# Rework of the last group's tail: fp32r split of the weight-spreading matmuls, reordered tail on the tensor, vector and pool engines, and a reordered start-up

A Trainium2 kernel in raw Bass, reviewed for correctness before it was run.

## The reference

~~~python
import numpy as np
import jax
import jax.numpy as jnp
def _softmax(x, axis=-1):
    return jax.nn.softmax(x, axis=axis)
def _gelu(x):
    return jax.nn.gelu(x, approximate=True)
def _silu(x):
    return jax.nn.silu(x)
def _sigmoid(x):
    return jax.nn.sigmoid(x)
def _layernorm(x, axis=-1, eps=1e-05):
    m = jnp.mean(x, axis=axis, keepdims=True)
    v = jnp.var(x, axis=axis, keepdims=True)
    return (x - m) / jnp.sqrt(v + eps)
def _scatter_add(tgt, idx, src, axis=0):
    return tgt.at[idx].add(src)
def _segment_sum(src, seg, n):
    return jax.ops.segment_sum(src, seg, n)
kernel_name = 'mk_xattn_ffn_d1_seqx_r8_4324cc'
def setup_inputs(seed: int=0):
    np.random.seed(seed)
    _w = jnp.asarray
    def _rec_inputs():
        import jax
        import jax.numpy as jnp
        _rk = jax.random.key(seed)
        x = -0.0002928 + 1 * jax.random.normal(jax.random.fold_in(_rk, 1), (16, 128, 128), jnp.float32)
        _lenS = 128 - jax.random.randint(jax.random.fold_in(_rk, 7), (16,), 0, max(1, 128 // 4) + 1, jnp.int32)
        _lenS2 = 128 - jax.random.randint(jax.random.fold_in(_rk, 8), (16,), 0, max(1, 128 // 4) + 1, jnp.int32)
        _ctx_1024P = jax.random.normal(jax.random.fold_in(_rk, 11), (16, 16, 128), jnp.float32)
        _ctx_1024c = jax.random.dirichlet(jax.random.fold_in(_rk, 511), 0.3 * jnp.ones((16,), jnp.float32), (16, 128))
        _ctx_1024t = jnp.einsum('bsk,bkd->bsd', _ctx_1024c, _ctx_1024P)
        _ctx_1024t = _ctx_1024t * jax.lax.rsqrt(jnp.mean(jnp.square(_ctx_1024t)) + 1e-12) * 0.953939
        ctx_1024 = -1.39393e-06 + 0.999914 * (_ctx_1024t + 0.3 * jax.random.normal(jax.random.fold_in(_rk, 611), (16, 128, 128), jnp.float32))
        return (x, ctx_1024)
    x, ctx_1024 = _rec_inputs()
    def _L0_xattn_setup():
        import jax, jax.numpy as jnp
        import numpy as np
        import math
        H = 16
        D = 128
        DH = D // H
        A = 1000.0
        def _alibi_bias(L, dtype):
            hh = jnp.arange(1, H + 1, dtype=jnp.float32)
            m = jnp.exp(-jnp.power(5000.0, (hh - 1.0) / (H - 1.0) * 0.8))
            seq = jnp.arange(L, dtype=jnp.float32)
            dist = jnp.abs(seq[:, None] - seq[None, :])
            bias = m[:, None, None] * jax.nn.softplus(A + dist)
            return bias.astype(dtype)
        key = jax.random.key(seed)
        ks = jax.random.split(key, 11)
        B, L = (2, 256)
        s = 1.0 / math.sqrt(D)
        inp = {'q': jax.random.normal(ks[0], (B, L, D), jnp.float32), 'k': jax.random.normal(ks[1], (B, L, D), jnp.float32), 'v': jax.random.normal(ks[2], (B, L, D), jnp.float32), 'Wq': jax.random.normal(ks[3], (D, D), jnp.float32) * s, 'bq': jnp.zeros((D,), jnp.float32), 'Wk': jax.random.normal(ks[4], (D, D), jnp.float32) * s, 'bk': jnp.zeros((D,), jnp.float32), 'Wv': jax.random.normal(ks[5], (D, D), jnp.float32) * s, 'bv': jnp.zeros((D,), jnp.float32), 'Wo': jax.random.normal(ks[6], (D, D), jnp.float32) * s, 'bo': jnp.zeros((D,), jnp.float32)}
        return inp
    _L0_xattn_all = _L0_xattn_setup()
    _L0_xattn_in = {k: v for k, v in _L0_xattn_all.items() if k in ('Wq', 'bq', 'Wk', 'bk', 'Wv', 'bv', 'Wo', 'bo')}
    del _L0_xattn_all
    def _L0_ffn_setup():
        import jax, jax.numpy as jnp
        import numpy as np
        B, S, D = (2, 256, 128)
        E, K, F = (16, 2, 64)
        FS = 128
        key = jax.random.key(seed)
        ks = jax.random.split(key, 8)
        def w(k, shape, fan_in):
            return jax.random.normal(k, shape, jnp.float32) / np.sqrt(fan_in).astype(np.float32)
        return {'x': jax.random.normal(ks[0], (B, S, D), jnp.float32), 'Wr': w(ks[1], (D, E), D), 'Wg': w(ks[2], (E, D, F), D), 'Wu': w(ks[3], (E, D, F), D), 'Wd': w(ks[4], (E, F, D), F), 'Sg': w(ks[5], (D, FS), D), 'Su': w(ks[6], (D, FS), D), 'Sd': w(ks[7], (FS, D), FS)}
    _L0_ffn_all = _L0_ffn_setup()
    _L0_ffn_in = {k: v for k, v in _L0_ffn_all.items() if k in ('Wr', 'Wg', 'Wu', 'Wd', 'Sg', 'Su', 'Sd')}
    del _L0_ffn_all
    return {'x': x, 'ctx_1024': ctx_1024, 'L0_xattn_Wq': _L0_xattn_in['Wq'], 'L0_xattn_bq': _L0_xattn_in['bq'], 'L0_xattn_Wk': _L0_xattn_in['Wk'], 'L0_xattn_bk': _L0_xattn_in['bk'], 'L0_xattn_Wv': _L0_xattn_in['Wv'], 'L0_xattn_bv': _L0_xattn_in['bv'], 'L0_xattn_Wo': _L0_xattn_in['Wo'], 'L0_xattn_bo': _L0_xattn_in['bo'], 'L0_ffn_Wr': _L0_ffn_in['Wr'], 'L0_ffn_Wg': _L0_ffn_in['Wg'], 'L0_ffn_Wu': _L0_ffn_in['Wu'], 'L0_ffn_Wd': _L0_ffn_in['Wd'], 'L0_ffn_Sg': _L0_ffn_in['Sg'], 'L0_ffn_Su': _L0_ffn_in['Su'], 'L0_ffn_Sd': _L0_ffn_in['Sd']}
def reference(x, ctx_1024, L0_xattn_Wq, L0_xattn_bq, L0_xattn_Wk, L0_xattn_bk, L0_xattn_Wv, L0_xattn_bv, L0_xattn_Wo, L0_xattn_bo, L0_ffn_Wr, L0_ffn_Wg, L0_ffn_Wu, L0_ffn_Wd, L0_ffn_Sg, L0_ffn_Su, L0_ffn_Sd):
    import jax
    import jax.numpy as jnp
    def _L0_xattn_ref(q, k, v, Wq, bq, Wk, bk, Wv, bv, Wo, bo):
        import jax, jax.numpy as jnp
        import numpy as np
        import math
        H = 16
        D = 128
        DH = D // H
        A = 1000.0
        def _alibi_bias(L, dtype):
            hh = jnp.arange(1, H + 1, dtype=jnp.float32)
            m = jnp.exp(-jnp.power(5000.0, (hh - 1.0) / (H - 1.0) * 0.8))
            seq = jnp.arange(L, dtype=jnp.float32)
            dist = jnp.abs(seq[:, None] - seq[None, :])
            bias = m[:, None, None] * jax.nn.softplus(A + dist)
            return bias.astype(dtype)
        B, L, _ = q.shape
        def proj(x, W, b):
            return (x @ W.T + b).reshape(B, L, H, DH).transpose(0, 2, 1, 3)
        Q = proj(q, Wq, bq)
        K = proj(k, Wk, bk)
        V = proj(v, Wv, bv)
        scores = jnp.einsum('bhid,bhjd->bhij', Q, K) / math.sqrt(DH)
        scores = scores + _alibi_bias(L, scores.dtype)[None]
        attn = jax.nn.softmax(scores, axis=-1)
        x = jnp.einsum('bhij,bhjd->bhid', attn, V)
        x = x.transpose(0, 2, 1, 3).reshape(B, L, D)
        return x @ Wo.T + bo
    def _L0_ffn_ref(x, Wr, Wg, Wu, Wd, Sg, Su, Sd):
        import jax, jax.numpy as jnp
        import numpy as np
        B, S, D = (2, 256, 128)
        E, K, F = (16, 2, 64)
        FS = 128
        b, s, d = x.shape
        T = b * s
        xf = x.reshape(T, d)
        shared = jax.nn.silu(xf @ Sg) * (xf @ Su) @ Sd
        probs = jax.nn.softmax(xf @ Wr, axis=-1)
        topk_p, topk_i = jax.lax.top_k(probs, K)
        n_exp = Wr.shape[1]
        cw = jnp.zeros((T, n_exp), x.dtype).at[jnp.arange(T)[:, None], topk_i].add(topk_p)
        def step(acc, ew):
            wg, wu, wd, c = ew
            y = jax.nn.silu(xf @ wg) * (xf @ wu) @ wd
            return (acc + y * c[:, None], None)
        routed, _ = jax.lax.scan(step, jnp.zeros_like(xf), (Wg, Wu, Wd, cw.T))
        return (routed + shared).reshape(b, s, d)
    x = x + _L0_xattn_ref(_layernorm(x, axis=-1), ctx_1024, ctx_1024, L0_xattn_Wq, L0_xattn_bq, L0_xattn_Wk, L0_xattn_bk, L0_xattn_Wv, L0_xattn_bv, L0_xattn_Wo, L0_xattn_bo)
    x = x + _L0_ffn_ref(_layernorm(x, axis=-1), L0_ffn_Wr, L0_ffn_Wg, L0_ffn_Wu, L0_ffn_Wd, L0_ffn_Sg, L0_ffn_Su, L0_ffn_Sd)
    return x
_drawn_inputs = setup_inputs
def setup_inputs(seed=0):
    import zlib
    import numpy as np
    out = dict(_drawn_inputs(seed))
    spreads = {'L0_xattn_bq': (0.0, 0.1),
     'L0_xattn_bk': (0.0, 0.1),
     'L0_xattn_bv': (0.0, 0.1),
     'L0_xattn_bo': (0.0, 0.1)}
    factors = {}
    for name, (base, spread) in spreads.items():
        noise = np.random.default_rng([zlib.crc32(name.encode()), seed]).standard_normal(out[name].shape)
        drawn = base * np.exp(spread * noise) if base else spread * noise
        out[name] = jnp.asarray(drawn.astype(out[name].dtype))
    for name, factor in factors.items():
        out[name] = (out[name] * factor).astype(out[name].dtype)
    return out
~~~

## The kernel before

This version passed the check below.

Parts that the change does not touch are left out, as marked.

~~~python
from contextlib import ExitStack
import numpy as np
import concourse.bass as bass
from concourse import mybir
F32 = mybir.dt.float32
F32R = mybir.dt.float32r
F16 = mybir.dt.float16
BF16 = mybir.dt.bfloat16
ALU = mybir.AluOpType
ACT = mybir.ActivationFunctionType
AX_X = mybir.AxisListType.X
P = 128
H, DH = 16, 8
HG = 4
NHG = H // HG
NB = 2
T = NB * P
E, FE = 16, 64
NCH = E * FE // P + 1
SHARED = NCH - 1
PAIRS = SHARED // 2
EPS = 1e-5
BIAS_A = 1000.0
BIAS_SCALE = 16384.0
SPLIT_SLOPES = 7
SMALL_SLOPES = 4
SROWS = 4 * DH
ZROWS = 96
AROWS = ZROWS + 2
# ... lines 30 to 40 left out
def xattn_moe_kernel(nc, x, ctxT, wqkvoT, bqk, bv, bo, wgT, wuT, wd, wr, c_ident, c_dist, c_select, out):
    NG = x.shape[1] // NB
# ... lines 43 to 48 left out
    with stack:
        def sb(name, shape, dt=F32):
            return stack.enter_context(nc.sbuf_tensor(name, shape, dt))
        def psum(name, shape):
            return stack.enter_context(nc.psum_tensor(name, shape, F32))
        def sem(name):
            return stack.enter_context(nc.semaphore(name))
# ... lines 56 to 78 left out
        stacks_sb = sb("stacks_sb", [AROWS, H, 2, T], F16)
        qs, ks = stacks_sb[:, :, 0], stacks_sb[:, :, 1]
        v_aug = sb("v_aug", [P, NB, 2, 4, 32])
        nmax = sb("nmax", [P, NB, H])
# ... lines 83 to 85 left out
        pv_sb = sb("pv_sb", [P, 4 * P])
        rden = sb("rden", [P, 4, 4])
        attn, attnT = sb("attn", [P, P]), sb("attnT", [P, P])
        xb = sb("xb", [P, NB, P])
        stats2, mv2 = sb("stats2", [P, NB, 6]), sb("mv2", [P, NB, 2])
        ve2, rstd2 = sb("ve2", [P, NB]), sb("rstd2", [P, NB])
        x2n = sb("x2n", [P, NB, P])
        x2_hi, x2_lo = sb("x2_hi", [P, T], F32R), sb("x2_lo", [P, T], F32R)
        lmax, lsh, le = sb("lmax", [P, NB]), sb("lsh", [P, NB, E]), sb("le", [P, NB, E])
        lsum, lrec = sb("lsum", [P, NB]), sb("lrec", [P, NB])
        pr = sb("pr", [P, NB, E + 8])
        top8, drop8 = sb("top8", [P, NB, 8]), sb("drop8", [P, NB, 8])
        rest = sb("rest", [P, NB, E + 8])
        cw = sb("cw", [P, NB, E])
        cwT = sb("cwT", [E, T])
        crep = sb("crep", [P, NCH - 1, T])
        th, tg = sb("th", [P, 2, T]), sb("tg", [P, 2, T])
        hid = sb("hid", [P, NCH, T])
        carrier, pool_carrier = sb("carrier", [P, 1]), sb("pool_carrier", [P, 2])
        cw_dram = nc.dram_tensor("cw_dram", [NG, E, T], F32, kind="Internal").ap()
        ps_s = [psum("ps_s0", [P, 512]), psum("ps_s1", [P, 512])]
        ps_st = [psum("ps_st0", [P, 512]), psum("ps_st1", [P, 512])]
        ps_pv = psum("ps_pv", [P, 512])
        ps_up = [psum("ps_up0", [P, 2, T]), psum("ps_up1", [P, 2, T])]
        ps_m = psum("ps_m", [P, 512])
        ps_nm = ps_pv[0:2 * H, T:T + P // 2].bitcast(F16)
        ps_qk, ps_v = ps_st[1], ps_s[1][:, 0:T]
        ps_x2T, ps_lg, ps_cwT = ps_st[0][:, 0:T], ps_st[0][:, T:T + NB * E], ps_pv[0:E, 0:T]
        ps_xT = ps_st[0][:, T:2 * T]
        ps_dn, ps_aT, ps_o = ps_m[:, 0:T], ps_m[:, T:T + P], ps_m[:, T + P:2 * T]
        ps_spread = [bank[:, i * T:(i + 1) * T] for bank in (ps_s[0], ps_s[1], ps_st[1], ps_st[0]) for i in range(2)]
        s_x, s_wqkvo, s_small, s_const, s_wexp = (sem(n) for n in ("s_x", "s_wqkvo", "s_small", "s_const", "s_wexp"))
        s_ctx, s_stack, s_cwd, s_crep, s_out = (sem(n) for n in ("s_ctx", "s_stack", "s_cwd", "s_crep", "s_out"))
        s_nm = [sem("s_nm0"), sem("s_nm1")]
        pool_setup, dve_setup, act_setup = sem("pool_setup"), sem("dve_setup"), sem("act_setup")
        xT_mm, qk_mm, v_mm, s_mm, nm_mm, st_mm, pv_mm, pvT_mm, aT_mm, o_mm, x2T_mm, lg_mm, cwT_mm, up_mm, dn_mm = (
            sem(n) for n in ("xT_mm", "qk_mm", "v_mm", "s_mm", "nm_mm", "st_mm", "pv_mm", "pvT_mm", "aT_mm", "o_mm",
                             "x2T_mm", "lg_mm", "cwT_mm", "up_mm", "dn_mm"))
        xT_sb, qkhi_sb, nm_sb, exp_sb, pvev_sb, aT_sb, x2hi_sb, lexp_sb, cwT_sb, tanh_sb = (
            sem(n) for n in ("xT_sb", "qkhi_sb", "nm_sb", "exp_sb", "pvev_sb", "aT_sb", "x2hi_sb", "lexp_sb", "cwT_sb",
                             "tanh_sb"))
        st1_sb, mv1_sb, xn_sb, qklo_sb, v_sb, max_sb, nh_sb, ns_sb, rden_sb, attn_sb, x1_sb, st2_sb, mv2_sb, x2n_sb = (
            sem(n) for n in ("st1_sb", "mv1_sb", "xn_sb", "qklo_sb", "v_sb", "max_sb", "nh_sb", "ns_sb", "rden_sb",
                             "attn_sb", "x1_sb", "st2_sb", "mv2_sb", "x2n_sb"))
        x2lo_sb, lmax_sb, lsh_sb, route_sb, cw_sb, tg_sb, hid_sb, y_sb = (
            sem(n) for n in ("x2lo_sb", "lmax_sb", "lsh_sb", "route_sb", "cw_sb", "tg_sb", "hid_sb", "y_sb"))
        ve1_sb, rstd1_sb, xb_sb, ve2_sb, rstd2_sb, hc_sb, pairs_sb, ctx_sb = (
            sem(n) for n in ("ve1_sb", "rstd1_sb", "xb_sb", "ve2_sb", "rstd2_sb", "hc_sb", "pairs_sb", "ctx_sb"))
        own = sem("pool_own")
        s_select, spread_mm, hw_sb = sem("s_select"), sem("spread_mm"), sem("hw_sb")
        first_pairs = sem("first_pairs")
        stack_pads = sem("stack_pads")
        ROUTE = 6
        def run_steps(eng, step):
            step(0, 1, 2, 3)
            with eng.Fori(0, (NG - 4) // 2) as turn:
                for k in range(1, 3):
                    step(*(turn * 2 + (k + i) for i in range(4)))
            step(NG - 3, NG - 2, NG - 1, None)
            step(NG - 2, NG - 1, None, None)
        block = stack.enter_context(nc.Block())
        @block.sync
        def _(sp):
            def stacks(p):
                if at_start(p):
# ... lines 151 to 153 left out
                for t in range(4):
                    sp.dma_start(stacks_sb[DH * t:DH * (t + 1)].rearrange("d h k t -> d h (k t)"),
                                 qk_parts[:, t].rearrange("p k t -> p (k t)")).then_inc(s_stack, 16)
            def shift_rows(a, b):
                sp.wait_ge(nm_sb, 2 * a + b + 1)
                sp.dma_start(qs[ZROWS:AROWS, :, b * P:(b + 1) * P], nmT[:, b, :]).then_inc(s_nm[b], 16)
            def spread_weights(f):
                if not at_start(f):
                    sp.wait_ge(hc_sb, PAIRS * f)
                sp.wait_ge(cwT_sb, f + 1)
                sp.dma_start(cw_dram[f], cwT[:]).then_inc(s_cwd, 16)
                sp.wait_ge(s_cwd, 16 * f + 16)
                for odd in range(2):
                    src = bass.AP(cw_dram.tensor, f * (E * T) + odd * T, [[0, FE], [2 * T, E // 2], [1, T]])
                    sp.dma_start(crep[FE * odd:FE * (odd + 1), :, :], src).then_inc(s_crep, 16)
            def store(f):
                sp.wait_ge(y_sb, f + 1)
                sp.dma_start(out[:, bass.ds(f * NB, NB), :], x1_all[:, bass.ds(f * NB, NB), :]).then_inc(s_out, 16)
            def step(f, a, p, q):
                if a is not None:
                    shift_rows(a, 0)
# ... lines 175 to 194 left out
            store(NG - 1)
            sp.wait_ge(s_out, 16 * NG)
        @block.tensor
        def _(pe):
            mm = nc.tensor.matmul
            def project_x(p):
# ... lines 201 to 205 left out
                last.then_inc(xT_mm, 1)
            def project_q(p):
                pe.wait_ge(xT_sb, p + 1)
                if at_start(p):
                    pe.wait_ge(dve_setup, 2)
                    pe.wait_ge(s_wqkvo, 32)
                mm(ps_qk[:, 0:T], wT[:, 0, :], xnT[:], start=True, stop=True)
            def project_k(p):
                if at_start(p):
                    pe.wait_ge(s_ctx, 16)
                elif isinstance(p, int) and p == 2:
                    pe.wait_ge(s_ctx, 32)
                mm(ps_qk[:, T:2 * T], wT[:, 1, :], ctx_all[:, bass.ds(p * T, T)], start=True, stop=True).then_inc(qk_mm, 1)
            def project_v(p):
                pe.wait_ge(ctx_sb, p + 1)
                if not at_start(p):
                    pe.wait_ge(max_sb, 2 * NHG * p)
                for b in range(NB):
                    last = mm(ps_v[:, b * P:(b + 1) * P], ctx_g[:, b * P:(b + 1) * P], wT[:, 2, :], start=True, stop=True)
                last.then_inc(v_mm, 1)
            def scores(a, b, g):
                bank, n = ps_s[g % 2], 2 * NHG * a + NHG * b + g
                if b == 0 and g == 0:
                    pe.wait_ge(s_stack, 64 * a + 64)
                    if at_start(a):
                        pe.wait_ge(act_setup, 1)
                        pe.wait_ge(own, 8)
                        pe.wait_ge(stack_pads, 1)
                elif b == 0 and g == 1:
                    pe.wait_ge(v_sb, a + 1)
                else:
                    pe.wait_ge(max_sb, n - 1)
                if g == 0:
                    mm(bank[:], dist16[:], slope_hi[:, 0:HG, :], start=True, stop=False, skip_group_check=True)
                for h in range(HG * g, HG * g + HG):
                    o = (h - HG * g) * P
                    last = mm(bank[:, o:o + P], qs[0:ZROWS, h, b * P:(b + 1) * P], ks[0:ZROWS, h, b * P:(b + 1) * P],
                              start=(g > 0), stop=True, skip_group_check=True)
                last.then_inc(s_mm, 1)
            def shift_T(a, b):
                pe.wait_ge(ns_sb, 2 * a + b + 1)
                if b == 1:
                    pe.wait_ge(nm_sb, 2 * a + 1)
                nc.tensor.transpose(ps_nm, nsplit[:, b, :, :].rearrange("p s h -> p (s h)"), ident16[:]).then_inc(nm_mm, 1)
            def scores_T(a, b, g, f=None, p=None):
                bank = ps_st[g % 2]
                if f is not None:
                    pe.wait_ge(lsh_sb, f + 1)
                if p is not None:
                    pe.wait_ge(qklo_sb, 2 * p + 2)
                if at_start(a) and b == 0:
                    if g >= 2:
                        pe.wait_ge(exp_sb, g - 1)
                else:
                    pe.wait_ge(exp_sb, 2 * NHG * a + NHG * b + g - 1)
                if g == 0:
                    pe.wait_ge(s_nm[b], 16 * a + 16)
                    if at_start(a):
                        pe.wait_ge(act_setup, 2)
                        pe.wait_ge(stack_pads, 2)
                h0, first = HG * g, True
                n_split = min(max(SPLIT_SLOPES - h0, 0), HG)
                n_small = min(max(SPLIT_SLOPES + SMALL_SLOPES - h0, 0), HG) - n_split
                if n_split:
                    for part in (slope_hi, slope_lo):
                        mm(bank[:, 0:n_split * P], dist16[:], part[:, h0:h0 + n_split, :], start=first, stop=False,
                           skip_group_check=True)
                        first = False
                if n_small:
                    j = h0 + n_split - SPLIT_SLOPES
                    mm(bank[:, n_split * P:(n_split + n_small) * P], dist16[:], slope_small[:, j:j + n_small, :],
                       start=first, stop=False, skip_group_check=True)
                    first = False
                for h in range(h0, h0 + HG):
                    o = (h - h0) * P
                    last = mm(bank[:, o:o + P], ks[:, h, b * P:(b + 1) * P], qs[:, h, b * P:(b + 1) * P],
                              start=first, stop=True, skip_group_check=True)
                    first = False
                last.then_inc(st_mm, 1)
            def weigh_values(a, b, f=None):
# ... lines 286 to 289 left out
                if f is not None:
                    pe.wait_ge(cwT_sb, f + 1)
                if not (at_start(a) and b == 0):
                    pe.wait_ge(attn_sb, 2 * a + b)
# ... lines 294 to 312 left out
            def project_out(a, b):
                pe.wait_ge(aT_sb, 2 * a + b + 1)
                mm(ps_o, attnT[:], wT[:, 3, :], start=True, stop=True).then_inc(o_mm, 1)
            def expert_in_T(f):
                pe.wait_ge(x2n_sb, NB * f + NB)
# ... lines 318 to 325 left out
            def weights_T(f, a):
# ... lines 327 to 329 left out
                for b in range(NB):
                    last = nc.tensor.transpose(ps_cwT[:, b * P:(b + 1) * P], cw[:, b, :], ident[:])
                last.then_inc(cwT_mm, 1)
            def up(f, c):
                if c == 0:
                    pe.wait_ge(x2hi_sb, f + 1)
# ... lines 336 to 338 left out
                if not (at_start(f) and c < 2):
                    pe.wait_ge(hid_sb, NCH * f + max(c - 1, 0))
                gate_up = ((wg_hi, wg_lo), (wu_hi, wu_lo))
                for k, weights in enumerate(gate_up):
# ... lines 343 to 349 left out
                last.then_inc(up_mm, 1)
            def down(f, chunks, out_product=None, weighted_sb=None):
                for c in chunks:
                    if c == 0:
                        if at_start(f):
                            pe.wait_ge(pool_setup, 1)
                        elif out_product is None:
                            pe.wait_ge(y_sb, f)
                        if out_product is not None:
                            pe.wait_ge(x1_sb, 2 * out_product + 2)
                    if c == SHARED:
                        pe.wait_ge(hid_sb, NCH * f + NCH)
                    elif weighted_sb is not None:
                        pe.wait_ge(weighted_sb, c + 1)
                    elif c % 2 == 0:
                        pe.wait_ge(hc_sb, PAIRS * f + c // 2 + 1)
                    for b in range(NB):
                        last = mm(ps_dn[:, b * P:(b + 1) * P], hid[:, c, b * P:(b + 1) * P], wd_sb[:, c, :],
                                  start=(c == 0 and b == 0), stop=(c == SHARED), skip_group_check=True)
                    last.then_inc(dn_mm, 1)
            def step(f, a, p, q):
                fs, as_, ps, qs_ = f is not None, a is not None, p is not None, q is not None
                def late_down(*chunks):
                    if fs and not at_start(f): down(f - 1, chunks, f)
                if as_: scores(a, 0, 0)
                if as_: scores(a, 0, 1)
                late_down(0, 1)
                if ps: project_q(p)
                if as_: scores(a, 0, 2)
                if fs: expert_in_T(f)
                if ps: project_k(p)
                if as_: scores(a, 0, 3)
                late_down(2)
                if fs: up(f, 0)
                if as_: scores(a, 1, 0)
                if fs: up(f, 1)
                if as_:
                    scores(a, 1, 1)
                    shift_T(a, 0)
                if fs: router(f)
                late_down(3)
                if as_: scores(a, 1, 2)
                if fs: up(f, 2)
                late_down(4)
                if as_: scores(a, 1, 3)
                if fs: up(f, 3)
                late_down(5)
                if as_: scores_T(a, 0, 0, f=f)
# ... lines 398 to 417 left out
                if as_:
                    scores_T(a, 1, 3)
                    attention_T(a, 0, f)
                if fs: up(f, 7)
                if as_:
                    weigh_values(a, 1)
                    project_out(a, 0)
                if ps: project_v(p)
                if as_: values_T(a, 1)
                if fs: up(f, 8)
                if as_:
                    attention_T(a, 1, f)
                if qs_: project_x(q)
                if as_: project_out(a, 1)
            step(None, None, None, 0)
            step(None, None, 0, 1)
            step(None, 0, 1, 2)
            run_steps(pe, step)
            f = NG - 1
            def spread(*chunks):
                for c in chunks:
                    mm(ps_spread[c], select[:, c, :], cwT[:], start=True, stop=True).then_inc(spread_mm, 1)
            down(f - 1, (0, 1), f)
            expert_in_T(f)
            up(f, 0)
            router(f)
            up(f, 1)
            down(f - 1, (2,))
            up(f, 2)
            down(f - 1, (3,))
            up(f, 3)
            down(f - 1, (4, 5))
            weights_T(f, None)
            down(f - 1, (6,))
            pe.wait_ge(cwT_sb, f + 1)
            pe.wait_ge(s_select, 16)
            spread(0, 1)
            up(f, 4)
            down(f - 1, (7, 8))
            spread(2, 3)
            up(f, 5)
            down(f, (0,), weighted_sb=hw_sb)
            spread(4, 5)
            up(f, 6)
            down(f, (1,), weighted_sb=hw_sb)
            spread(6, 7)
            up(f, 7)
            down(f, (2,), weighted_sb=hw_sb)
            up(f, 8)
            down(f, range(3, NCH), weighted_sb=hw_sb)
        @block.scalar
        def _(act):
            fn = nc.scalar.activation
            def x_T(p):
                act.wait_ge(xT_mm, p + 1)
                fn(xnT[:], ps_xT, ACT.Copy).then_inc(xT_sb, 1)
            def qk_high(p):
                act.wait_ge(qk_mm, p + 1)
                if at_start(p):
                    act.wait_ge(dve_setup, 2)
                else:
                    act.wait_ge(s_stack, 64 * p)
                for k in range(2):
                    fn(qk_parts[:, 0, k, :], ps_qk[:, k * T:(k + 1) * T], ACT.Identity, bias=bqk_sb[:, k:k + 1]).then_inc(qkhi_sb, 1)
            def shift_copy(a, b):
                act.wait_ge(nm_mm, 2 * a + b + 1)
                if not at_start(a):
                    act.wait_ge(s_nm[b], 16 * a)
                fn(nmT[:, b, :], ps_nm, ACT.Copy).then_inc(nm_sb, 1)
            def exponential(a, b, g):
                act.wait_ge(st_mm, 2 * NHG * a + NHG * b + g + 1)
                if g == 0 and not at_start(a):
                    act.wait_ge(pv_mm, 2 * a + b - 1)
                fn(probs[:, b, g * HG * P:(g + 1) * HG * P], ps_st[g % 2][:], ACT.Exp).then_inc(exp_sb, 1)
            def values_copy(a, b):
                act.wait_ge(pv_mm, 2 * a + b + 1)
                if not (at_start(a) and b == 0):
                    act.wait_ge(pvT_mm, 2 * a + b)
                fn(pv_sb[:], ps_pv[:], ACT.Copy).then_inc(pvev_sb, 1)
            def attention_copy(a, b):
                act.wait_ge(aT_mm, 2 * a + b + 1)
                if not (at_start(a) and b == 0):
                    act.wait_ge(o_mm, 2 * a + b)
                fn(attnT[:], ps_aT, ACT.Copy).then_inc(aT_sb, 1)
            def x2_high(f):
                act.wait_ge(x2T_mm, f + 1)
                if not at_start(f):
                    act.wait_ge(up_mm, NCH * f)
                fn(x2_hi[:], ps_x2T, ACT.Copy).then_inc(x2hi_sb, 1)
            def router_exp(f):
                act.wait_ge(lsh_sb, f + 1)
                if not at_start(f):
                    act.wait_ge(route_sb, ROUTE * f)
                fn(le[:], lsh[:], ACT.Exp).then_inc(lexp_sb, 1)
            def weights_copy(f):
                act.wait_ge(cwT_mm, f + 1)
                if not at_start(f):
                    act.wait_ge(s_cwd, 16 * f)
                fn(cwT[:], ps_cwT, ACT.Copy).then_inc(cwT_sb, 1)
            def tanh(f, c):
                act.wait_ge(up_mm, NCH * f + c + 1)
                if not (at_start(f) and c < 2):
                    act.wait_ge(tg_sb, NCH * f + max(c - 1, 0))
                fn(th[:, c % 2, :], ps_up[c % 2][:, 0, :], ACT.Tanh, scale=0.5).then_inc(tanh_sb, 1)
            def step(f, a, p, q):
                fs, as_, ps, qs_ = f is not None, a is not None, p is not None, q is not None
                if fs: x2_high(f)
# ... lines 525 to 564 left out
            act.dma_start(wd_sb[:], wd).then_inc(s_wexp, 16)
            act.dma_start(select[:], c_select).then_inc(s_select, 16)
            act.wait_ge(s_const, 32)
            step(None, None, None, 0)
            for h in range(SPLIT_SLOPES):
                last = fn(slope_hi[:, h, :], ident[:], ACT.Copy, scale=float(m_hi[h]))
            last.then_inc(act_setup, 1)
            step(None, None, 0, 1)
            for h in range(SPLIT_SLOPES):
                fn(slope_lo[:, h, :], ident[:], ACT.Copy, scale=float(m_lo[h]))
            for j in range(SMALL_SLOPES):
                last = fn(slope_small[:, j, :], ident[:], ACT.Copy, scale=float(m[SPLIT_SLOPES + j]))
            last.then_inc(act_setup, 1)
            act.wait_ge(s_wexp, 64)
            fn(wg_hi[:], wg_sb[:], ACT.Copy).then_inc(act_setup, 1)
            fn(wu_hi[:], wu_sb[:], ACT.Copy).then_inc(act_setup, 1)
            fn(wr_hi[:], wr_sb[:], ACT.Copy).then_inc(act_setup, 1)
            step(None, 0, 1, 2)
            run_steps(act, step)
            f = NG - 1
            x2_high(f)
            tanh(f, 0)
            router_exp(f)
            tanh(f, 1)
            tanh(f, 2)
            tanh(f, 3)
            weights_copy(f)
            for c in range(4, NCH):
                tanh(f, c)
        @block.vector
        def _(dve):
            v = nc.vector
            def carry_wait():
                v.memset(carrier[:], 0.0)
            def norm1_stats(p):
                if at_start(p):
                    dve.wait_ge(s_x, 16)
                elif isinstance(p, int) and p == 2:
                    dve.wait_ge(s_x, 32)
                for b in range(NB):
                    v.bn_stats(stats1[:, b, :], x_all[:, p * NB + b, :]).then_inc(st1_sb, 1)
            def norm1_mean(p):
# ... lines 607 to 621 left out
            def qk_low(p, k):
# ... lines 623 to 625 left out
                v.scalar_tensor_tensor(out=qk_parts[:, 1, k, :], in0=ps_qk[:, k * T:(k + 1) * T], scalar=bqk_sb[:, k:k + 1],
                                       in1=qk_parts[:, 0, k, :], op0=ALU.add, op1=ALU.subtract).then_inc(qklo_sb, 1)
            def pair_first_parts():
                dve.wait_ge(qklo_sb, 2)
# ... lines 630 to 645 left out
            def row_max(a, b, g):
                dve.wait_ge(s_mm, 2 * NHG * a + NHG * b + g + 1)
                v.tensor_reduce(nmax[:, b, HG * g:HG * g + HG], ps_s[g % 2][:].rearrange("p (h j) -> p h j", h=HG), AX_X, ALU.max,
                                negate=True).then_inc(max_sb, 1)
            def max_high(a, b):
                dve.wait_ge(max_sb, 2 * NHG * a + NHG * (b + 1))
                v.tensor_copy(nsplit[:, b, 0, :], nmax[:, b, :]).then_inc(nh_sb, 1)
            def max_low(a, b):
                dve.wait_ge(nh_sb, 2 * a + b + 1)
                v.tensor_tensor(nsplit[:, b, 1, :], nmax[:, b, :], nsplit[:, b, 0, :], ALU.subtract).then_inc(ns_sb, 1)
            def row_sums(a, b):
                dve.wait_ge(pvT_mm, 2 * a + b + 1)
# ... lines 658 to 684 left out
            def norm2(a, b):
# ... lines 686 to 689 left out
                v.tensor_scalar(x2n[:, b, :], x1_all[:, a * NB + b, :], mv2[:, b, 0:1], rstd2[:, b:b + 1],
                                ALU.subtract, ALU.mult).then_inc(x2n_sb, 1)
            def x2_low(f):
                dve.wait_ge(x2hi_sb, f + 1)
                if not at_start(f):
                    dve.wait_ge(up_mm, NCH * f)
                v.tensor_tensor(x2_lo[:], ps_x2T, x2_hi[:].bitcast(F32), ALU.subtract).then_inc(x2lo_sb, 1)
            logits = ps_lg.rearrange("p (b e) -> p b e", b=NB)
            def router_max(f):
                dve.wait_ge(lg_mm, f + 1)
                v.tensor_reduce(lmax[:], logits, AX_X, ALU.max).then_inc(lmax_sb, 1)
            def router_shift(f):
                if not at_start(f):
                    dve.wait_ge(lexp_sb, f)
                dve.wait_ge(lmax_sb, f + 1)
                v.tensor_tensor(lsh[:], logits, lmax[:].unsqueeze(2).to_broadcast([P, NB, E]), ALU.subtract).then_inc(lsh_sb, 1)
            def route(f, i):
                if i == 0:
# ... lines 708 to 726 left out
                else:
                    if not at_start(f):
                        dve.wait_ge(cwT_mm, f)
                    v.tensor_tensor(cw[:], pr[:, :, 0:E], rest[:, :, 0:E], ALU.subtract).then_inc(cw_sb, 1)
                    return
                last.then_inc(route_sb, 1)
            def gate(f, c):
                dve.wait_ge(tanh_sb, NCH * f + c + 1)
                v.scalar_tensor_tensor(out=tg[:, c % 2, :], in0=th[:, c % 2, :], scalar=1.0, in1=ps_up[c % 2][:, 0, :],
                                       op0=ALU.add, op1=ALU.mult).then_inc(tg_sb, 1)
            def hidden(f, c):
                dve.wait_ge(tg_sb, NCH * f + c + 1)
                v.tensor_tensor(hid[:, c, :], tg[:, c % 2, :], ps_up[c % 2][:, 1, :], ALU.mult).then_inc(hid_sb, 1)
            def residual2(f):
                dve.wait_ge(dn_mm, NCH * f + NCH)
                x1 = x1_all[:, bass.ds(f * NB, NB), :]
                v.tensor_tensor(x1, ps_dn.rearrange("p (b d) -> p b d", b=NB), x1, ALU.add).then_inc(y_sb, 1)
            def weights_low():
                dve.wait_ge(act_setup, 5)
                v.tensor_tensor(wg_lo[:], wg_sb[:], wg_hi[:].bitcast(F32), ALU.subtract).then_inc(dve_setup, 1)
                v.tensor_tensor(wu_lo[:], wu_sb[:], wu_hi[:].bitcast(F32), ALU.subtract).then_inc(dve_setup, 1)
                v.tensor_tensor(wr_lo[:], wr_sb[:], wr_hi[:].bitcast(F32), ALU.subtract).then_inc(dve_setup, 1)
            def step(f, a, p, q):
                fs, as_, ps, qs_ = f is not None, a is not None, p is not None, q is not None
                late = fs and not at_start(f)
# ... lines 752 to 806 left out
                if fs:
                    gate(f, 6)
                    hidden(f, 6)
                if fs: gate(f, 7)
                if as_: residual1(a, 0)
                if fs: hidden(f, 7)
                if as_:
                    norm2_stats(a, 0)
                    row_sums(a, 1)
                    norm2_mean(a, 0)
                    normalise(a, 1)
                if ps: values(p)
                if as_:
                    norm2(a, 0)
                    residual1(a, 1)
                    norm2_stats(a, 1)
                    norm2_mean(a, 1)
            v.memset(stacks_sb[2 * SROWS:ZROWS].bitcast(F32), 0.0).then_inc(stack_pads, 1)
            dve.wait_ge(s_wqkvo, 32)
            v.tensor_scalar(wT[:, 0, :], wT[:, 0, :], q_scale, None, ALU.mult).then_inc(dve_setup, 1)
            v.tensor_scalar(bqk_sb[:, 0:1], bqk_sb[:, 0:1], q_scale, None, ALU.mult).then_inc(dve_setup, 1)
            step(None, None, None, 0)
            step(None, None, 0, 1)
            v.memset(ks[ZROWS:AROWS].bitcast(F32), two_ones).then_inc(stack_pads, 1)
            step(None, 0, 1, 2)
            run_steps(dve, step)
            f = NG - 1
            def weigh_chunk(c):
                dve.wait_ge(spread_mm, c + 1)
                dve.wait_ge(hid_sb, NCH * f + c + 1)
                v.tensor_tensor(hid[:, c, :], hid[:, c, :], ps_spread[c], ALU.mult).then_inc(hw_sb, 1)
            gate(f - 1, 8)
            norm2(f, 1)
            hidden(f - 1, 8)
            x2_low(f)
            gate(f, 0)
            router_max(f)
            hidden(f, 0)
            router_shift(f)
            gate(f, 1)
            route(f, 0)
            hidden(f, 1)
            for i in range(1, 4):
                route(f, i)
            gate(f, 2)
            route(f, 4)
            hidden(f, 2)
            route(f, 5)
            route(f, 6)
            gate(f, 3)
            hidden(f, 3)
            gate(f, 4)
            hidden(f, 4)
            weigh_chunk(0)
            residual2(f - 1)
            gate(f, 5)
            hidden(f, 5)
            weigh_chunk(1)
            gate(f, 6)
            weigh_chunk(2)
            hidden(f, 6)
            weigh_chunk(3)
            gate(f, 7)
            weigh_chunk(4)
            hidden(f, 7)
            weigh_chunk(5)
            gate(f, 8)
            weigh_chunk(6)
            hidden(f, 8)
            weigh_chunk(7)
            residual2(f)
        @block.gpsimd
        def _(pool):
# ... lines 880 to 916 left out
            def pair_parts(p):
# ... lines 918 to 922 left out
                for i in range(2):
                    g.tensor_copy(qk_parts[:, 2 + i, 0, :], qk_parts[:, 1 - i, 0, :]).then_inc(pairs_sb, 1)
            def weigh_experts(f, pair):
                if pair == 0:
                    pool.wait_ge(s_crep, 32 * f + 32)
                pool.wait_ge(hid_sb, NCH * f + 2 * pair + 2)
                h2, c2 = hid[:, 2 * pair:2 * pair + 2, :], crep[:, 2 * pair:2 * pair + 2, :]
                g.tensor_tensor(h2, h2, c2, ALU.mult).then_inc(hc_sb, 1)
            def step(f, a, p, q):
                if f is not None and not at_start(f):
                    for pair in range(1, PAIRS):
                        weigh_experts(f - 1, pair)
                if p is not None and not at_start(p):
                    pair_parts(p)
                if q is not None:
                    inverse_deviation1(q)
                if a is not None:
                    add_bo(a)
                if p is not None:
                    copy_ctx(p)
                if f is not None:
                    weigh_experts(f, 0)
                if a is not None:
                    inverse_deviation2(a, 0)
                    inverse_deviation2(a, 1)
            g.memset(neg_half[:], -0.5).then_inc(own, 1)
            g.memset(eps_sb[:], EPS).then_inc(own, 1)
            g.memset(v_aug[:], 1.0).then_inc(own, 1)
            g.memset(pr[:, :, E:], -1.0).then_inc(own, 1)
            g.memset(drop8[:], -1.0).then_inc(own, 1)
            pool.wait_ge(own, 5)
            g.memset(v_aug[:, :, 1, :, DH:3 * DH], 0.0).then_inc(own, 1)
            pool.wait_ge(own, 6)
            g.memset(stacks_sb[SROWS:2 * SROWS].bitcast(F32), 0.0).then_inc(own, 1)
            pool.wait_ge(own, 7)
            step(None, None, None, 0)
            pool.wait_ge(s_const, 32)
            pool.wait_ge(rstd1_sb, 1)
            g.tensor_copy(ident16[:], ident[:]).then_inc(own, 1)
            pool.wait_ge(own, 8)
            step(None, None, 0, 1)
            step(None, 0, 1, 2)
            pool.wait_ge(rstd2_sb, 2)
            pool.wait_ge(s_wexp, 64)
            g.tensor_scalar(wd_sb[:], wd_sb[:], 0.5, None, ALU.mult).then_inc(pool_setup, 1)
            pool.wait_ge(pool_setup, 1)
            run_steps(pool, step)
            for pair in range(1, PAIRS):
                weigh_experts(NG - 2, pair)
def kernel(x, ctx_1024, L0_xattn_Wq, L0_xattn_bq, L0_xattn_Wk, L0_xattn_bk, L0_xattn_Wv, L0_xattn_bv, L0_xattn_Wo,
           L0_xattn_bo, L0_ffn_Wr, L0_ffn_Wg, L0_ffn_Wu, L0_ffn_Wd, L0_ffn_Sg, L0_ffn_Su, L0_ffn_Sd):
    import numpy as np
    import concourse.bacc as bacc
    from concourse.bass_utils import run_bass_kernel_spmd
    def rows(a):
        return np.ascontiguousarray(a)
    def by_dim(w):
        return np.asarray(w).reshape(H, DH, -1).transpose(2, 1, 0).reshape(P, P)
    x, ctx = np.asarray(x), np.asarray(ctx_1024)
    B = x.shape[0]
    arrays = {
        "x": rows(x.transpose(1, 0, 2)),
        "ctxT": rows(ctx.transpose(2, 0, 1).reshape(P, B * P)),
        "wqkvoT": rows(np.stack([by_dim(L0_xattn_Wq), by_dim(L0_xattn_Wk), np.asarray(L0_xattn_Wv).T,
# ... lines 987 to 989 left out
        "wgT": rows(np.concatenate([np.asarray(L0_ffn_Wg).transpose(1, 0, 2).reshape(P, E * FE), np.asarray(L0_ffn_Sg)],
                                   axis=1).reshape(P, NCH, P)),
        "wuT": rows(np.concatenate([np.asarray(L0_ffn_Wu).transpose(1, 0, 2).reshape(P, E * FE), np.asarray(L0_ffn_Su)],
                                   axis=1).reshape(P, NCH, P)),
# ... lines 994 to 999 left out
    aps = {n: nc.dram_tensor(f"in_{n}", a.shape, mybir.dt.from_np(a.dtype), kind="ExternalInput").ap()
           for n, a in arrays.items()}
    out = nc.dram_tensor("out_y", (P, B, P), F32, kind="ExternalOutput").ap()
# ... lines 1003 to 1006 left out
~~~

## The change

The change shortens both ends of the pipeline. In the tail, the routing weights are split into `cwT_hi` and `cwT_lo` in fp32r, so each spread onto 128 partitions is two fp32r matmuls instead of one fp32 matmul. The remaining `down`, `up` and `spread` calls are reordered so that PE waits less, and Pool weighs pairs 1 and 2 of group 6 earlier. At start-up the padding memset is cut in two, the first layer norm runs before the weight scaling, and the second group's Q/K projections move behind the first four score groups.

~~~diff
--- before.py
+++ after.py
@@ -97,8 +97,10 @@
         top8, drop8 = sb("top8", [P, NB, 8]), sb("drop8", [P, NB, 8])
         rest = sb("rest", [P, NB, E + 8])
         cw = sb("cw", [P, NB, E])
         cwT = sb("cwT", [E, T])
+        select_r = sb("select_r", [E, SHARED, P], F32R)
+        cwT_hi, cwT_lo = sb("cwT_hi", [E, T], F32R), sb("cwT_lo", [E, T], F32R)
         crep = sb("crep", [P, NCH - 1, T])
         th, tg = sb("th", [P, 2, T]), sb("tg", [P, 2, T])
         hid = sb("hid", [P, NCH, T])
         carrier, pool_carrier = sb("carrier", [P, 1]), sb("pool_carrier", [P, 2])
@@ -131,9 +133,10 @@
             sem(n) for n in ("x2lo_sb", "lmax_sb", "lsh_sb", "route_sb", "cw_sb", "tg_sb", "hid_sb", "y_sb"))
         ve1_sb, rstd1_sb, xb_sb, ve2_sb, rstd2_sb, hc_sb, pairs_sb, ctx_sb = (
             sem(n) for n in ("ve1_sb", "rstd1_sb", "xb_sb", "ve2_sb", "rstd2_sb", "hc_sb", "pairs_sb", "ctx_sb"))
         own = sem("pool_own")
-        s_select, spread_mm, hw_sb = sem("s_select"), sem("spread_mm"), sem("hw_sb")
+        s_select, select_sb, cwTlo_sb, spread_mm, hw_sb = (
+            sem(n) for n in ("s_select", "select_sb", "cwTlo_sb", "spread_mm", "hw_sb"))
         first_pairs = sem("first_pairs")
         stack_pads = sem("stack_pads")
         ROUTE = 6
         def run_steps(eng, step):
@@ -229,9 +232,9 @@
                     pe.wait_ge(s_stack, 64 * a + 64)
                     if at_start(a):
                         pe.wait_ge(act_setup, 1)
                         pe.wait_ge(own, 8)
-                        pe.wait_ge(stack_pads, 1)
+                        pe.wait_ge(stack_pads, 2)
                 elif b == 0 and g == 1:
                     pe.wait_ge(v_sb, a + 1)
                 else:
                     pe.wait_ge(max_sb, n - 1)
@@ -261,9 +264,9 @@
                 if g == 0:
                     pe.wait_ge(s_nm[b], 16 * a + 16)
                     if at_start(a):
                         pe.wait_ge(act_setup, 2)
-                        pe.wait_ge(stack_pads, 2)
+                        pe.wait_ge(stack_pads, 3)
                 h0, first = HG * g, True
                 n_split = min(max(SPLIT_SLOPES - h0, 0), HG)
                 n_small = min(max(SPLIT_SLOPES + SMALL_SLOPES - h0, 0), HG) - n_split
                 if n_split:
@@ -373,13 +376,16 @@
                     if fs and not at_start(f): down(f - 1, chunks, f)
                 if as_: scores(a, 0, 0)
                 if as_: scores(a, 0, 1)
                 late_down(0, 1)
-                if ps: project_q(p)
+                if ps and fs: project_q(p)
                 if as_: scores(a, 0, 2)
                 if fs: expert_in_T(f)
-                if ps: project_k(p)
+                if ps and fs: project_k(p)
                 if as_: scores(a, 0, 3)
+                if ps and not fs:
+                    project_q(p)
+                    project_k(p)
                 late_down(2)
                 if fs: up(f, 0)
                 if as_: scores(a, 1, 0)
                 if fs: up(f, 1)
@@ -435,37 +441,39 @@
             run_steps(pe, step)
             f = NG - 1
             def spread(*chunks):
                 for c in chunks:
-                    mm(ps_spread[c], select[:, c, :], cwT[:], start=True, stop=True).then_inc(spread_mm, 1)
-            down(f - 1, (0, 1), f)
+                    mm(ps_spread[c], select_r[:, c, :], cwT_hi[:], start=True, stop=False, skip_group_check=True)
+                    mm(ps_spread[c], select_r[:, c, :], cwT_lo[:], start=False, stop=True,
+                       skip_group_check=True).then_inc(spread_mm, 1)
+            down(f - 1, (0, 1, 2, 3), f)
             expert_in_T(f)
+            down(f - 1, (4,))
             up(f, 0)
             router(f)
             up(f, 1)
-            down(f - 1, (2,))
+            down(f - 1, (5,))
             up(f, 2)
-            down(f - 1, (3,))
+            down(f - 1, (6,))
             up(f, 3)
-            down(f - 1, (4, 5))
             weights_T(f, None)
-            down(f - 1, (6,))
+            up(f, 4)
+            down(f - 1, (7,))
             pe.wait_ge(cwT_sb, f + 1)
-            pe.wait_ge(s_select, 16)
+            pe.wait_ge(cwTlo_sb, 1)
+            pe.wait_ge(select_sb, 1)
             spread(0, 1)
-            up(f, 4)
-            down(f - 1, (7, 8))
+            up(f, 5)
+            down(f - 1, (8,))
             spread(2, 3)
-            up(f, 5)
+            up(f, 6)
+            spread(4, 5)
             down(f, (0,), weighted_sb=hw_sb)
-            spread(4, 5)
-            up(f, 6)
+            up(f, 7)
+            spread(6, 7)
             down(f, (1,), weighted_sb=hw_sb)
-            spread(6, 7)
-            up(f, 7)
-            down(f, (2,), weighted_sb=hw_sb)
             up(f, 8)
-            down(f, range(3, NCH), weighted_sb=hw_sb)
+            down(f, range(2, NCH), weighted_sb=hw_sb)
         @block.scalar
         def _(act):
             fn = nc.scalar.activation
             def x_T(p):
@@ -581,15 +589,18 @@
             fn(wr_hi[:], wr_sb[:], ACT.Copy).then_inc(act_setup, 1)
             step(None, 0, 1, 2)
             run_steps(act, step)
             f = NG - 1
+            act.wait_ge(s_select, 16)
+            fn(select_r[:], select[:], ACT.Copy).then_inc(select_sb, 1)
             x2_high(f)
             tanh(f, 0)
             router_exp(f)
             tanh(f, 1)
             tanh(f, 2)
             tanh(f, 3)
-            weights_copy(f)
+            act.wait_ge(cwT_mm, f + 1)
+            fn(cwT_hi[:], ps_cwT, ACT.Copy).then_inc(cwT_sb, 1)
             for c in range(4, NCH):
                 tanh(f, c)
         @block.vector
         def _(dve):
@@ -820,13 +831,14 @@
                     norm2(a, 0)
                     residual1(a, 1)
                     norm2_stats(a, 1)
                     norm2_mean(a, 1)
-            v.memset(stacks_sb[2 * SROWS:ZROWS].bitcast(F32), 0.0).then_inc(stack_pads, 1)
+            v.memset(stacks_sb[2 * SROWS:ZROWS, 0:H // 2].bitcast(F32), 0.0).then_inc(stack_pads, 1)
+            step(None, None, None, 0)
             dve.wait_ge(s_wqkvo, 32)
             v.tensor_scalar(wT[:, 0, :], wT[:, 0, :], q_scale, None, ALU.mult).then_inc(dve_setup, 1)
             v.tensor_scalar(bqk_sb[:, 0:1], bqk_sb[:, 0:1], q_scale, None, ALU.mult).then_inc(dve_setup, 1)
-            step(None, None, None, 0)
+            v.memset(stacks_sb[2 * SROWS:ZROWS, H // 2:].bitcast(F32), 0.0).then_inc(stack_pads, 1)
             step(None, None, 0, 1)
             v.memset(ks[ZROWS:AROWS].bitcast(F32), two_ones).then_inc(stack_pads, 1)
             step(None, 0, 1, 2)
             run_steps(dve, step)
@@ -854,13 +866,15 @@
             route(f, 5)
             route(f, 6)
             gate(f, 3)
             hidden(f, 3)
+            dve.wait_ge(cwT_sb, f + 1)
+            v.tensor_tensor(cwT_lo[:], ps_cwT, cwT_hi[:].bitcast(F32), ALU.subtract).then_inc(cwTlo_sb, 1)
             gate(f, 4)
             hidden(f, 4)
             weigh_chunk(0)
+            gate(f, 5)
             residual2(f - 1)
-            gate(f, 5)
             hidden(f, 5)
             weigh_chunk(1)
             gate(f, 6)
             weigh_chunk(2)
@@ -943,8 +957,11 @@
                 if f is not None:
                     weigh_experts(f, 0)
                 if a is not None:
                     inverse_deviation2(a, 0)
+                    if p is None:
+                        for pair in range(1, PAIRS - 1):
+                            weigh_experts(f, pair)
                     inverse_deviation2(a, 1)
             g.memset(neg_half[:], -0.5).then_inc(own, 1)
             g.memset(eps_sb[:], EPS).then_inc(own, 1)
             g.memset(v_aug[:], 1.0).then_inc(own, 1)
@@ -966,10 +983,9 @@
             pool.wait_ge(s_wexp, 64)
             g.tensor_scalar(wd_sb[:], wd_sb[:], 0.5, None, ALU.mult).then_inc(pool_setup, 1)
             pool.wait_ge(pool_setup, 1)
             run_steps(pool, step)
-            for pair in range(1, PAIRS):
-                weigh_experts(NG - 2, pair)
+            weigh_experts(NG - 2, PAIRS - 1)
 def kernel(x, ctx_1024, L0_xattn_Wq, L0_xattn_bq, L0_xattn_Wk, L0_xattn_bk, L0_xattn_Wv, L0_xattn_bv, L0_xattn_Wo,
            L0_xattn_bo, L0_ffn_Wr, L0_ffn_Wg, L0_ffn_Wu, L0_ffn_Wd, L0_ffn_Sg, L0_ffn_Su, L0_ffn_Sd):
     import numpy as np
     import concourse.bacc as bacc
~~~

## The check

The check is the build for the chip, then a run in the instruction-level simulator with its race detector on. The run must end, and the outputs must be finite and agree with the reference within bounds. The ways it can end:

A. it passes
B. a data race: two accesses to the same memory (SBUF, PSUM or DRAM) that nothing orders, a PSUM bank conflict among them
C. a semaphore race: a wait that different increments can meet, or an increment or clear that is not ordered with a wait and can change what the wait sees
D. deadlock or hang: instructions wait on each other for ever, whether the build finds the cycle, the simulator stops, or the run times out
E. NaN or inf turns up in an output or on the way
F. wrong values: finite, but they differ from the reference by more than the check allows
G. a read of memory that was never written or still holds another tile's data, or an access out of bounds
H. the build refuses the kernel: no space, an operand or instruction that the hardware rules do not allow, or a check of the builder such as low-precision accumulation
I. the chip stops the program with an error

## The review, before the run

Sizes: NG = 8, T = 256, NCH = 9, PAIRS = 4, and the tail has f = 7. Each of the eight PSUM tensors fills one bank.

**Spread banks (least trust).** `ps_spread` puts two chunks in each bank: chunks 0 and 1 are the halves of `ps_s[0]`. DVE reads chunk c after `dve.wait_ge(spread_mm, c + 1)`, which covers chunk c but, for even c, not its neighbour. What matters is whether the neighbour's matmul is also ordered before the read.

- Old order: `spread(0, 1)` came before `up(f, 4)`. DVE reaches `weigh_chunk(0)` after `hidden(f, 4)`, which follows `gate(f, 4)`, `tanh(f, 4)` and `up_mm`. Both spreads were therefore complete.
- New order: `up(f, 4)`, `down(f - 1, (7,))`, three waits, `spread(0, 1)`, `up(f, 5)`. DVE still runs `hidden(f, 4)` then `weigh_chunk(0)`, but `up(f, 4)` now says nothing about the spreads.
- The waits left before that read are `spread_mm >= 1` and `hid_sb >= 64`. Neither covers the two matmuls of chunk 1, which write `ps_s[0][:, 256:512]` while DVE may read `ps_s[0][:, 0:256]`. The bytes differ, but the bank and all four quadrants are the same.
- The Trainium skill's PSUM page makes a TensorE write beside a VectorE read in one bank and quadrant a collision, even at disjoint columns.
- Later pairs are safe. Chunk 1 is read after `gate(f, 5)`, and `up(f, 5)` follows both spreads. Chunk 2 follows `gate(f, 6)`, chunk 4 `gate(f, 7)` and chunk 6 `gate(f, 8)`; each matching `up` comes after its pair.
- Timing may hide it: DVE runs a gate and a hidden after `cwT_lo`, while PE issues four short matmuls. That is not an ordering.
- The kernel elsewhere guards by bank: `down` waits for `x1_sb` although `ps_o` and `ps_dn` are disjoint columns of `ps_m`.

**`cwT_hi` / `cwT_lo`.** ACT copies `ps_cwT` after `cwT_mm >= 8`. DVE subtracts after `cwT_sb >= 8`. PE waits for `cwT_sb`, `cwTlo_sb` and `select_sb`. Nothing writes `ps_pv` afterwards. The fp32r pattern matches `x2_hi`/`x2_lo`, and the hi/lo sum keeps precision. Each accumulation group closes before the next `start=True` in its bank.

**Tail deadlock.** `up(f, 4)` needs `hid_sb >= 66`, which is `hidden(7, 2)`. `cwT_lo` comes before `gate(f, 4)` on DVE and needs PE only through `weights_T(f, None)`, so the `cwTlo_sb` wait closes no cycle. `residual2(6)` needs `dn_mm >= 63`; `down(f - 1, (8,))` follows `up(f, 5)`, which `gate(f, 5)` also needs. `down(f, (0,))` needs `y_sb >= 7` and `hw_sb >= 1`, both reachable.

**`hid` reuse.** Every `up(7, c)` still follows `down(6, c)` on PE, so `hidden(7, c)` cannot overwrite a chunk still being read.

**Pool.** `p is None` with `a` set happens only in `step(6, 7, None, None)`. Pairs 1 and 2 run there and pair 3 after the loop, so `hc_sb` still reaches 28 in order. Their waits (`hid_sb` 58 and 60) are met before DVE needs `inverse_deviation2(7, 1)`.

**Pads.** DVE makes three increments of `stack_pads` in program order. The 96-row reads wait for 2 and the 98-row reads for 3. The memsets cover heads 0–7 and 8–15.

**Start-up.** The first DVE step does not need `dve_setup`; `project_q` still waits for 2. Moving `project_k` behind `scores(0, 0, 3)` adds a dependence on `row_max(0, 0, 1)`. It is safe unless `qk_low(1, ...)` precedes that on DVE; those lines are not shown, but that order is unlikely.

**Space and shapes.** The new tiles add 6 KiB per partition; the visible tiles leave ample room. `select_r` is `[16, 8, 128]` and matches its use as a stationary operand.

Chances: A 22%, B 66%, C 2%, D 4%, E 1%, F 2%, G 1%, H 2%, I 0%.

Forecast: B.

## The result

The version failed with a data race.

~~~text
PsumBankConflict: PSUM bank conflict (core 0): DVE READ(ps_s0) and the earlier PE WRITE(ps_s0) both use PSUM bank 0, partitions 0-31, and nothing orders them: the earlier instruction is PE instruction #1528 and engine DVE is only synchronized with PE instructions through #1526. Two engines may not access one 2048-byte PSUM bank within the same 32-partition quadrant at the same time, reads included and whether or not their bytes overlap (here partitions 0-127 on PE and 0-127 on DVE): the bank is one single-ported RAM per partition and the hardware does not arbitrate. On trn2 the NEFF runs to completion and NRT reports TRAINIUM_NC_ERROR_TYPE_PSUM_COLLISION (NRT_EXEC_COMPLETED_WITH_ERR, code 1004), a colliding read can return corrupted data and a colliding Activation or DVE write is mostly dropped; measured for every pairing of a PE write, an Activation read or write and a DVE read or write in one block, clean across quadrants and across banks. Order the two with a semaphore wait, or put them on different banks. (neuron-cc's scheduler fences such pairs, in a pass concourse does not run; Tile serializes the accesses to each PSUM bank.)
Prior Instruction I-1919 :  PE Matmult out=[dt.float32@ps_s0_set+256:[[512, 128], [1, 256]]] in=[dt.float32r@cwT_lo_set:[[256, 16], [1, 256]], dt.float32r@select_r_set+128:[[1024, 16], [1, 128]]] start_tensor_calc=False stop_tensor_calc=True tile_size=(32, 128) tile_position=(0, 0)  update:S[spread_mm]++1
Current Instruction I-3752 : DVE TensorTensor wait:S[hid_sb]>=64 out=[dt.float32@hid_set:[[2304, 128], [1, 256]]] in=[dt.float32@hid_set:[[2304, 128], [1, 256]], dt.float32@ps_s0_set:[[512, 128], [1, 256]]] op=AluOpType.mult  update:S[hw_sb]++1
~~~

## The repair

A later version passed the same check. Against the failing version:

~~~diff
--- before.py
+++ after.py
@@ -437,20 +437,20 @@
                 if as_: project_out(a, 1)
             step(None, None, None, 0)
             step(None, None, 0, 1)
             step(None, 0, 1, 2)
             run_steps(pe, step)
             f = NG - 1
             def spread(*chunks):
                 for c in chunks:
                     mm(ps_spread[c], select_r[:, c, :], cwT_hi[:], start=True, stop=False, skip_group_check=True)
-                    mm(ps_spread[c], select_r[:, c, :], cwT_lo[:], start=False, stop=True,
-                       skip_group_check=True).then_inc(spread_mm, 1)
+                    last = mm(ps_spread[c], select_r[:, c, :], cwT_lo[:], start=False, stop=True, skip_group_check=True)
+                last.then_inc(spread_mm, 1)
             down(f - 1, (0, 1, 2, 3), f)
             expert_in_T(f)
             down(f - 1, (4,))
             up(f, 0)
             router(f)
             up(f, 1)
             down(f - 1, (5,))
             up(f, 2)
             down(f - 1, (6,))
@@ -838,19 +838,19 @@
             v.tensor_scalar(wT[:, 0, :], wT[:, 0, :], q_scale, None, ALU.mult).then_inc(dve_setup, 1)
             v.tensor_scalar(bqk_sb[:, 0:1], bqk_sb[:, 0:1], q_scale, None, ALU.mult).then_inc(dve_setup, 1)
             v.memset(stacks_sb[2 * SROWS:ZROWS, H // 2:].bitcast(F32), 0.0).then_inc(stack_pads, 1)
             step(None, None, 0, 1)
             v.memset(ks[ZROWS:AROWS].bitcast(F32), two_ones).then_inc(stack_pads, 1)
             step(None, 0, 1, 2)
             run_steps(dve, step)
             f = NG - 1
             def weigh_chunk(c):
-                dve.wait_ge(spread_mm, c + 1)
+                dve.wait_ge(spread_mm, c // 2 + 1)
                 dve.wait_ge(hid_sb, NCH * f + c + 1)
                 v.tensor_tensor(hid[:, c, :], hid[:, c, :], ps_spread[c], ALU.mult).then_inc(hw_sb, 1)
             gate(f - 1, 8)
             norm2(f, 1)
             hidden(f - 1, 8)
             x2_low(f)
             gate(f, 0)
             router_max(f)
             hidden(f, 0)
~~~

## Which parts matter

Each of these was run through the same check:

- only the part of the repair at lines 446 to 447 (from `mm(ps_spread[c], select_r[:, c, :], cwT_lo[:], start=False, stop=True,`) of the failing version: deadlocked ("DeadlockException: Deadlock detected! / simulate(): machine quiescent with 40 timeline(s) still parked — deadlock: /   core 0 I-1977: parked on DeviceAcquire { device: Engine { engine: PE, component: WAIT_STAGE }, role: OTHER, parts: DeviceParts { mask: 65535, mode: 0 } }")
- only the part of the repair at lines 847 to 847 (from `dve.wait_ge(spread_mm, c + 1)`) of the failing version: failed with a data race, as before

## Why

**The fault.** `ps_spread` puts two chunks in each bank. Chunks 0 and 1 are columns 0–255 and 256–511 of `ps_s[0]`. DVE reads chunk c after `dve.wait_ge(spread_mm, c + 1)`, and each chunk raises `spread_mm` once. Of the spread matmuls, `weigh_chunk(0)` therefore waits only for chunk 0's, although chunk 1's matmuls write the same bank.

The version before had the same wait. There PE issued `spread(0, 1)` and then `up(f, 4)`. DVE reaches `weigh_chunk(0)` only after `gate(f, 4)`, which waits for `tanh(f, 4)`, which waits for `up(f, 4)`. Matmuls complete in program order, so both spreads were finished. The order was borrowed from an unrelated instruction.

The change moves `up(f, 4)` ahead of `spread(0, 1)` and leaves DVE's sequence at `gate(f, 4)`, `hidden(f, 4)`, `weigh_chunk(0)`. `gate(f, 4)` now proves nothing about the spreads. The added waits on `cwT_sb` and `cwTlo_sb` do not order DVE after chunk 1 either.

**The message.** The DVE instruction waits for `hid_sb` at 64 = 9·7 + 0 + 1 and reads `ps_s0` from offset 0, so it is `weigh_chunk(0)`. The PE instruction writes `ps_s0_set+256` from `cwT_lo` and `select_r_set+128`, so it is the second matmul of chunk 1. `spread(0, 1)` issues four matmuls in a row. If #1528 is the fourth, #1526 is chunk 0's second, the one whose increment meets `spread_mm` 1. DVE is synchronised exactly that far.

The later pairs are still covered by a following `up`:
- chunk 2 is read after `gate(f, 6)`;
- chunk 4 is read after `gate(f, 7)`;
- chunk 6 is read after `gate(f, 8)`.

**The repair.** The increment moves to the last matmul of each `spread` call, so one count means that a whole bank is finished. Four calls give four increments, and the wait becomes `c // 2 + 1`, from 1 to 4. Both chunks of a bank now wait for the bank's last write. This adds the missing edge. It is a cure and does not merely silence the check.

Neither half works alone.

- **The wait alone.** Chunk 0 still waits for 1, and 1 is still met by chunk 0 alone. That run failed with the race as before.
- **The increment alone.** The waits still climb to 8 while only four increments exist. On DVE, `weigh_chunk(3)` is met by the fourth. Later in DVE's order, `weigh_chunk(4)` waits for 5, which nothing ever supplies. On PE all four `spread` calls and `up(f, 8)` lie behind. The last call, `down(f, range(2, NCH), weighted_sb=hw_sb)`, passes chunks 2 and 3 and then waits at chunk 4 for `hw_sb` 5, which `weigh_chunk(4)` would raise. PE waits for DVE, and DVE waits for a count that does not exist. That run deadlocked. The printed line does not tie I-1977 to a particular statement.

The fp32r split, pad memsets, start-up order, Pool reordering and moved `residual2` stay as they were in the version that passed, so none of them needed repair to pass this check.

**Smaller repairs, not run.** Changing only DVE's wait to `2 * (c // 2) + 2` should give the same order with the old increments. Moving `up(f, 4)` back behind `spread(0, 1)` should also restore the edge, but leaves it implicit.

The evidence does not show whether the two accesses would overlap in time on a real run.

## On a chip

Yes, if the two accesses overlap in time: the Trainium skill's PSUM page reports that a TensorE write beside a VectorE read in one bank and quadrant, at disjoint columns too, raises `PSUM_COLLISION` (status 1004), and that colliding readers mostly get wrong data. Nothing in the code prevents the overlap, since chunk 0's increment releases DVE while chunk 1's matmuls may still be running. Whether this schedule actually makes them meet is not shown.

## The review in hindsight

The review named the exact pair of accesses and the right letter. The step that decided it was mapping `ps_spread` onto banks and asking whether "the neighbour's matmul is also ordered before the read", instead of stopping at the wait for chunk c.

It then found what had ordered that neighbour before, the path from `up(f, 4)` through `tanh` and `gate(f, 4)`, and saw that the new PE order removes it. It checked chunks 1, 2, 4 and 6 the same way and found them covered by later `up` calls, as the code shows; the report names one pair and says nothing of the others.

Its remark that "Timing may hide it" was followed at once by "That is not an ordering", which is the standard the race detector applies. The other counts, such as `hc_sb` reaching 28 and `stack_pads` reaching 3, agree with the repaired version, which kept those lines and passed. No flaw that bears on the result appears.

## What to carry to other kernels

When two tiles share a PSUM bank and quadrant, check that a read of one is ordered, before or after, against other engines' accesses to both tiles and not just to its own; here a wait for the bank's last write gave the missing order. When a change moves instructions on one engine, list which waits on other engines used the moved instruction as proof that something earlier had finished. When the number of increments per call changes, change every wait on that semaphore with it: here one half alone left the race and the other deadlocked.
